# A change to a kernel

A Trainium2 kernel in raw Bass. Each change is traced through the code before it is run; then its result is given, and at the end why.

## The inputs

From the reference program:

~~~python
kernel_name = 'mk_seq_preln_d1_jaxref_r4_7e21e1'
~~~

The reference program's inputs, by name, type and shape:

~~~text
L0_attn_x: float32 [8, 512, 256]
L0_attn_Wq: float32 [256, 256]
L0_attn_Wk: float32 [256, 256]
L0_attn_Wv: float32 [256, 256]
L0_attn_Wo: float32 [256, 256]
L0_attn_norm_w: float32 [256]
L0_ffn_gate_w: float32 [256, 8]
L0_ffn_dense_1_w: float32 [8, 1024, 256]
L0_ffn_dense_1_b: float32 [8, 1024]
L0_ffn_dense_2_w: float32 [8, 256, 512]
L0_ffn_dense_2_b: float32 [8, 256]
~~~

## The kernel

This version passes the check below. Parts that the changes do not touch are left out, as marked.

~~~python
import math
from contextlib import ExitStack
import concourse.bass as bass
from concourse import mybir
ALU = mybir.AluOpType
ACT = mybir.ActivationFunctionType
AX = mybir.AxisListType.X
F32 = mybir.dt.float32
F16 = mybir.dt.float16
I32 = mybir.dt.int32
P = 128
NSEQ, L, D = 8, 512, 256
T = NSEQ * L
C = L // P
KD = D // P
NH = KD
HALF = P // 2
E, FF = 8, 512
FJ = FF // P
RT = 256
SR = RT // P
REGION = T + RT
SPARE = E * REGION
NT = 2 * T // RT + E - 1
ROW = 2 * D + 8
WORDS = ROW // 2
SX = 2.0 ** 11
SW = 2.0 ** 8
SH = 2.0 ** 8
ALPHA, LIMIT = 1.702, 9.0
SILU_MAX = ALPHA * LIMIT / (1 + math.exp(-ALPHA * LIMIT))
EPS_LN, EPS_RMS = 1e-5, 1e-6
WCH = 1024
W1COLS, W2COLS = E * KD * 2 * FF, E * FJ * D
NCH = (W1COLS + W2COLS) // WCH
CPS = NCH // NSEQ
SETUP, ROUTE_A, ROUTE_B, PLAN, WSTEPS = 12, 13, 10, 18, 4
CF = {}
_at = 0
for _name, _n in (("ident", P), ("mask", P), ("base", E), ("tie", E), ("eidx", E), ("tile", NT), ("tile_row", NT),
                  ("half", C), ("ones", E), ("low", 1), ("tok", T // P)):
    CF[_name] = (_at, _at + _n)
    _at += _n
CFN = _at
class Seq:
    def __init__(self, j, c, unroll=2):
        self.j, self.c = j, c
        self.n = unroll * j + c
        self.par = c % 2
        self.half = unroll // 2 * j + c // 2
    def upto(self, per, count=None):
        return self.n * per + (per if count is None else count)
    def upto_half(self, per):
        return self.half * per + per
class Tile(Seq):
    def __init__(self, j, c):
        super().__init__(j, c, 4)
        self.slot = c % 4
        self.turn = j + c // 4
def build_kernel(nc, x, wqkv, wo, norm_w, gate_w, we, b1, b2, cf, ch, pad, out):
    rows_dram = nc.dram_tensor("dispatched_rows", (SPARE + REGION, WORDS), I32).ap()
    with ExitStack() as ctx:
        def sb(name, shape, dt=F32):
            return ctx.enter_context(nc.sbuf_tensor(name, shape, dt))
        def sem(name):
            return ctx.enter_context(nc.semaphore(name))
# ... lines 67 to 77 left out
        xs = sb("xs", [P, 2, C, D])
        xr = sb("xr", [P, C, D])
        xhl = sb("xhl", [P, 2, C, D], F16)
        xT = sb("xT", [P, 2, KD, L], F16)
        ff = sb("ff", [P, NH * L])
        kk = sb("kk", [P, NH, L])
# ... lines 84 to 91 left out
        ots = sb("ots", [P, NH, L])
        xn2 = sb("xn2", [P, C, D])
        x2T = sb("x2T", [P, KD, L])
        rows = sb("rows", [P, 2, C, ROW], F16)
        st = sb("st", [P, C, 6])
        st2 = sb("st2", [P, C, 6])
# ... lines 98 to 113 left out
        dest = sb("dest", [P, 2, 2, C], I32)
# ... lines 115 to 123 left out
        ps = ctx.enter_context(nc.psum_tensor("ps", [P, 8, 512], F32))
        def bank(i):
            return ps[:, i, :]
        def bank16(i):
            return ps[:, i, :].bitcast(F16)
        def const(name):
            a, b = CF[name]
            return cfs[:, a:b]
        identh, upper, ones16 = chs[:, 0:P], chs[:, P:2 * P], chs[:, 2 * P:3 * P]
        ident = const("ident")
        names = """x_in0 x_in1 xr_in x2_out small_in wq_in wo_in const_in st_in0 st_in1 pads_in pad_out zero_out
            setup split_high split_low we_scaled we_high we_low
            ln1_stats ln1_mv ln1_var rstd1 xn_ready xh_ready xl_ready t1_done xT_ready kp_done qp_done vp_done
            sig_k dec_ready sig_q v_ready scan_prep scan_done mid_done rmid_done e_done q_done qt_ready re_done kt_ready
            a_done at_ready kt_done kts_ready kv_done sm_ready ot_done ots_ready sq_ready ss_done ssv_ready rms_ready
            y_done x2_ready ln2_stats ln2_mv ln2_var rstd2 xn2_ready rowhi_ready rowlo_ready x2t_done x2T_ready lg_done
            route_a wsig_ready rk_done route_b tok_ready disp0 disp1 plan_done
            xg_in0 xg_in1 xg_in2 xg_in3 tx_done xtc_ready g1_done sv_ready h_ready g2_done y_ready meta_ready w_ready added held""".split()
        S = {n: sem(n) for n in names}
        x_in, disp, st_in = ([S[f"{n}{i}"] for i in range(2)] for n in ("x_in", "disp", "st_in"))
        xg_in = [S[f"xg_in{i}"] for i in range(4)]
        rows32 = rows[:].bitcast(F32)
        rows_i = rows[:].bitcast(I32)
        wq_stage = qt[:].rearrange("p a h l -> p (a h l)")[:, 0:3 * KD * D]
        def flat(t):
            names = " ".join("abcde"[:len(t.shape) - 1])
            return t[:].rearrange(f"p {names} -> p ({names})") if len(t.shape) > 2 else t[:]
        def row_buffer(t, i):
            return t[:, i.slot // 2, i.slot % 2 * SR:(i.slot % 2 + 1) * SR]
        def xTm(i):
            return flat(xT)[:, i.par * 4 * RT:(i.par + 1) * 4 * RT].rearrange("p (q t) -> p q t", t=RT)
        def silu_of(i):
            return flat((kk, qq)[i.par]).rearrange("p (q t) -> p q t", t=RT)
        def value_of(i):
            return flat((ff, at)[i.par]).rearrange("p (q t) -> p q t", t=RT)
        def hhl(i):
            return flat((ots, xn2)[i.par]).bitcast(F16).rearrange("p (a q t) -> p a q t", a=2, t=RT)
        def y_of(i):
            return flat(x2T)[:, i.par * SR * D:(i.par + 1) * SR * D].rearrange("p (s d) -> p s d", d=D)
        block = ctx.enter_context(nc.Block())
        x_v = x.rearrange("(s p) d -> p s d", p=P)
        out_v = out.rearrange("(s p) d -> p s d", p=P)
        def wait(eng, name, value):
            if isinstance(value, int) and value <= 0:
                return
            eng.wait_ge(S[name] if isinstance(name, str) else name, value)
        def wait_apart(eng, *waits):
            for name, v in waits:
                wait(eng, name, v)
                if not isinstance(v, int):
                    eng.sem_inc(S["held"], 1)
        def pipelined(eng, first, last, one, unroll=2):
            assert (last - first + 1) % unroll == 0
            with eng.Fori(0, (last - first + 1) // unroll) as j:
                for u in range(unroll):
                    one(j, first + u)
        def stages(c):
            return [0 <= q < NSEQ for q in (c + 2, c + 1, c, c - 1)]
        def iterations(eng, one):
            for c in (-2, -1, 0):
                one(0, c)
            pipelined(eng, 1, 4, one)
            for c in range(5, NSEQ + 1):
                one(0, c)
        @block.sync
        def _(sp):
            sp.dma_start(cfs[:], cf).then_inc(S["const_in"], 16)
            sp.dma_start(xs[:, 0], x_v[:, 0:C]).then_inc(x_in[0], 16)
            sp.dma_start(chs[:], ch).then_inc(S["const_in"], 16)
            sp.dma_start(qt[:].rearrange("p a h l -> p (a h l)")[:, 0:3 * KD * D], wqkv).then_inc(S["wq_in"], 16)
            sp.dma_start(xs[:, 1], x_v[:, C:2 * C]).then_inc(x_in[1], 16)
            sp.dma_start(wos[:], wo).then_inc(S["wo_in"], 16)
            sp.dma_start(nws[:], norm_w).then_inc(S["wo_in"], 16)
            sp.dma_start(gws[:], gate_w).then_inc(S["small_in"], 16)
            sp.dma_start(b1s[:], b1).then_inc(S["small_in"], 16)
            for p in range(2):
                sp.dma_start(vv[p:p + 1].rearrange("p a c d -> p (a c d)"), b2).then_inc(S["small_in"], 16)
            sp.dma_start(pads[:], pad).then_inc(S["pads_in"], 16)
            sp.dma_start(xr[:], x_v[:, 0:C]).then_inc(S["xr_in"], 16)
            sp.wait_ge(S["pads_in"], 16)
            sp.dma_start(rows_dram[SPARE:SPARE + RT, :].rearrange("(s p) n -> p s n", p=P), pads[:]).then_inc(S["pad_out"], 16)
            sp.wait_ge(S["setup"], 1)
            sp.dma_start(out_v[:, T // P:T // P + SR, :], resets[:, 0:SR * D].rearrange("p (s d) -> p s d", d=D)).then_inc(S["zero_out"], 16)
            def weights_in(m, slot):
                wait_apart(sp, ("we_low", m - 1))
                sp.dma_start(wst[:, slot], we[:, bass.ds(m * WCH, WCH)]).then_inc(st_in[slot], 16)
            weights_in(0, 0)
            weights_in(1, 1)
            def one(j, c):
                b = Seq(j, c)
                if 0 <= c:
                    for q in range(CPS if c < NSEQ - 1 else CPS - 2):
                        weights_in(b.n * CPS + 2 + q, (CPS * c + q) % 2)
                    wait_apart(sp, ("x2_ready", b.upto(C)))
                    sp.dma_start(out_v[:, bass.ds(b.n * C, C)], xr[:]).then_inc(S["x2_out"], 16)
                if c + 3 < NSEQ:
                    a = Seq(j, c + 3)
                    wait_apart(sp, ("xl_ready", b.upto(1, 2)),
                                   ("ss_done", b.upto(1)))
                    sp.dma_start(xs[:, a.par], x_v[:, bass.ds(a.n * C, C)]).then_inc(x_in[a.par], 16)
                if 0 <= c < NSEQ - 1:
                    wait_apart(sp, ("x2_out", b.upto(16)), ("xn2_ready", b.upto(C)))
                    a = Seq(j, c + 1)
                    sp.dma_start(xr[:], x_v[:, bass.ds(a.n * C, C)]).then_inc(S["xr_in"], 16)
            one(0, -1)
            one(0, 0)
            pipelined(sp, 1, 4, one)
            for c in range(5, NSEQ):
                one(0, c)
            sp.wait_ge(S["plan_done"], PLAN)
            for e in range(E):
                row = sp.value_load(plani[0:1, 2, e:e + 1], min_val=0, max_val=SPARE - RT)
                sp.dma_start(rows_dram[bass.ds(row, RT), :].rearrange("(s p) n -> p s n", p=P), pads[:]).then_inc(S["pad_out"], 16)
            sp.wait_ge(S["pad_out"], 16 * (E + 1))
            for i in range(2):
                sp.wait_ge(disp[i], 16 * 2 * C * NSEQ // 2)
            def tile_in(j, c):
                i = Tile(j, c)
                wait_apart(sp, ("tx_done", i.upto(1, -3)),
                               ("meta_ready", i.upto(2, -6)))
                row = sp.value_load(roff[0:1, bass.ds(i.n, 1)], min_val=0, max_val=SPARE)
                sp.dma_start(row_buffer(rows_i, i), rows_dram[bass.ds(row, RT), :].rearrange("(s p) n -> p s n", p=P)).then_inc(xg_in[i.slot], 16)
            for c in range(7):
                tile_in(0, c)
            pipelined(sp, 7, NT - 1, tile_in, 4)
            sp.wait_ge(S["x2_out"], 16 * NSEQ)
            sp.wait_ge(S["zero_out"], 16)
            sp.wait_ge(S["added"], 32 * NT)
        @block.tensor
        def _(pe):
            def chunk(c):
                return slice(c * P, (c + 1) * P)
            def transposed_x(b, part):
                wait(pe, "xT_ready", b.upto(2, 0))
                wait(pe, "x2_ready", b.upto(C, -C))
                wait(pe, ("xh_ready", "xl_ready")[part], b.upto(1))
                for k in range(KD):
                    for c in range(C):
                        mm = pe.transpose(bank16(part)[:, k * L + c * P:k * L + (c + 1) * P],
                                          xhl[:, part, c, k * P:(k + 1) * P], identh)
                mm.then_inc(S["t1_done"], 1)
            def three(o, lhs, rhs):
                terms = [(k, a, c) for k in range(KD) for a, c in ((0, 0), (0, 1), (1, 0))]
                for n, (k, a, c) in enumerate(terms):
                    mm = pe.matmul(o, lhs(a, k), rhs(c, k), start=n == 0, stop=n == len(terms) - 1)
                return mm
            def project_heads(b, which, name):
                for h in range(NH):
                    if which == 1:
                        wait(pe, "v_ready", b.upto(2, h - 1))
                        if h == 0:
                            wait(pe, "xT_ready", b.upto(2))
                    else:
                        wait(pe, "sig_k", b.upto(2 * NH, 2 * h + 2))
                    three(bank(2 + h), lambda a, k: wp[:, a, which, k, h * P:(h + 1) * P],
                          lambda a, k: xT[:, a, k, :]).then_inc(S[name], 1)
            def project_v(b):
                for pair in range(2):
                    wait(pe, "q_done", b.upto(NH, pair + 1))
                    for c in range(2 * pair, 2 * pair + 2):
                        mm = three(bank(2 + pair)[:, c % 2 * D:(c % 2 + 1) * D],
                                   lambda a, k: xT[:, a, k, chunk(c)], lambda a, k: wp[:, a, 2, k, :])
                    mm.then_inc(S["vp_done"], 1)
            def scores(b):
                wait(pe, "kt_ready", b.upto(1))
                wait(pe, "qt_ready", b.upto(1))
                wait(pe, "ssv_ready", b.upto(1, 0))
                wait(pe, "route_b", b.upto(ROUTE_B, 2 - 2 * ROUTE_B))
                for h in range(NH):
                    for c in range(C):
                        mm = pe.matmul(bank(4 + h)[:, chunk(c)], kk[:, h, chunk(c)], qt[:, b.par, h, chunk(c)],
                                       start=True, stop=True)
                    mm.then_inc(S["a_done"], 1)
            def keys(b):
                for h in range(NH):
                    wait(pe, "sq_ready", b.upto(NH, h + 1 - NH))
                    for c in range(C - 1):
                        mm = pe.transpose(bank(6 + h)[:, chunk(c)], kk[:, h, chunk(c)], ident)
                    mm.then_inc(S["kt_done"], 1)
            def states(b):
                wait(pe, "at_ready", b.upto(2 * NH))
                wait(pe, "kts_ready", b.upto(NH))
                wait(pe, "v_ready", b.upto(2))
                for h in range(NH):
                    for c in range(C - 1):
                        mm = pe.matmul(bank(4 + h)[:, chunk(c)], kTs[:, h, c, :], vv[:, b.par, c, h * P:(h + 1) * P],
                                       start=True, stop=True)
                mm.then_inc(S["kv_done"], 1)
            def outputs(b):
                wait(pe, "sm_ready", b.upto(5))
                for h in range(NH):
                    for c in range(C):
                        mm = pe.matmul(bank(6 + h)[:, chunk(c)], vv[:, b.par, c, h * P:(h + 1) * P], at[:, h, c, :],
                                       start=True, stop=c == 0)
                        if c:
                            mm = pe.matmul(bank(6 + h)[:, chunk(c)], sm[:, c - 1, h, :], qt[:, b.par, h, chunk(c)],
                                           start=False, stop=True)
                    mm.then_inc(S["ot_done"], 1)
            def squares(b):
                wait(pe, "sq_ready", b.upto(NH))
                for c in range(C):
                    for h in range(NH):
                        mm = pe.matmul(bank(4)[:, c:c + 1], xs[:, 1 - b.par].rearrange("p c d -> p (c d)")[:, h * L + c * P:h * L + (c + 1) * P],
                                       const("ones")[:, 0:1], start=h == 0, stop=h == NH - 1)
                mm.then_inc(S["ss_done"], 1)
            def mixed(b, last):
                if not last:
                    wait(pe, "xT_ready", b.upto(2, 4))
                wait(pe, "x2T_ready", b.upto(KD, 0))
                for c in range(C):
                    for h in range(NH):
                        mm = pe.matmul(bank(c // 2)[:, c % 2 * D:(c % 2 + 1) * D], ots[:, h, chunk(c)], wos[:, h, :],
                                       start=h == 0, stop=h == NH - 1)
                    if c % 2:
                        mm.then_inc(S["y_done"], 1)
            def transposed_x2(b, last):
                wait(pe, "xn2_ready", b.upto(C))
                if not last:
                    wait(pe, "xT_ready", b.upto(2, 6))
                for k in range(KD):
                    for c in range(C):
                        mm = pe.transpose(bank(k)[:, chunk(c)], xn2[:, c, k * P:(k + 1) * P], ident)
                    mm.then_inc(S["x2t_done"], 1)
            def gates(b, last=False):
                wait(pe, "x2T_ready", b.upto(KD))
                if not last:
                    wait(pe, "sm_ready", b.upto(5, 10))
                for c in range(C):
                    for k in range(KD):
                        mm = pe.matmul(bank(5)[:, c * E:(c + 1) * E], x2T[:, k, chunk(c)], gws[:, k, :],
                                       start=k == 0, stop=k == KD - 1)
                mm.then_inc(S["lg_done"], 1)
            def ranks(b):
                wait(pe, "route_a", b.upto(ROUTE_A))
                for c in range(C):
                    for d in range(c + 1):
                        mm = pe.matmul(bank(5)[:, 64 + c * E:64 + (c + 1) * E], upper if d == c else ones16, msel[:, d, :],
                                       start=d == 0, stop=d == c)
                for d in range(C):
                    mm = pe.matmul(bank(5)[:, 128:128 + E], ones16, msel[:, d, :], start=d == 0, stop=d == C - 1)
                mm.then_inc(S["rk_done"], 1)
            def one(j, c):
                n, p, m, r = stages(c)
                a1, a, b, z = (Seq(j, c + 2 - q) for q in range(4))
                if r:
                    transposed_x2(z, last=not p)
                if p:
                    project_heads(a, 1, "kp_done")
                if r:
                    gates(z, last=not m)
                if m:
                    outputs(b)
                if r:
                    ranks(z)
                if p:
                    project_heads(a, 0, "qp_done")
                if m:
                    squares(b)
                    mixed(b, last=not p)
                if p:
                    project_v(a)
                    scores(a)
                    keys(a)
                if n:
                    transposed_x(a1, 0)
                if p:
                    states(a)
                if n:
                    transposed_x(a1, 1)
            pe.wait_ge(S["const_in"], 32)
            pe.wait_ge(S["small_in"], 64)
            pe.wait_ge(S["split_low"], 1)
            pe.wait_ge(S["setup"], SETUP)
            iterations(pe, one)
            def tile_transposed(i):
                wait(pe, xg_in[i.slot], i.turn * 16 + 16)
                wait(pe, "xtc_ready", i.upto(1, -1))
                for part in range(2):
                    for k in range(KD):
                        for s in range(SR):
                            mm = pe.transpose(bank16(4 + i.par)[:, (2 * part + k) * RT + s * P:(2 * part + k) * RT + (s + 1) * P],
                                              row_buffer(rows, i)[:, s, part * D + k * P:part * D + (k + 1) * P], identh)
                mm.then_inc(S["tx_done"], 1)
            def up(i, e):
                pe.wait_ge(S["xtc_ready"], i.upto(1))
                for j in range(FJ):
                    wait(pe, "sv_ready", i.upto(2 * FJ, 2 * j + 2 - 2 * FJ))
                    for g in range(2):
                        terms = [(k, a, c) for k in range(KD) for a, c in ((0, 0), (0, 1), (1, 0))]
                        for n, (k, a, c) in enumerate(terms):
                            lhs = wes[:, a, bass.ds(e * (KD * 2 * FF) + (k * 2 * FF + g * FF + j * P), P)]
                            mm = pe.matmul(bank(j)[:, g * RT:(g + 1) * RT], lhs, xTm(i)[:, 2 * c + k, :],
                                           start=n == 0, stop=n == len(terms) - 1)
                    mm.then_inc(S["g1_done"], 1)
            def down(i, e):
                pe.wait_ge(S["h_ready"], i.upto(4))
                wait(pe, "y_ready", i.upto(SR, -SR))
                for s in range(SR):
                    o = bank(6 + i.par)[:, s * D:(s + 1) * D]
                    pe.matmul(o, ones2[0:2, :], b2s[0:2, bass.ds(e * D, D)], start=True, stop=False)
                    for j in range(FJ):
                        for a, c in ((0, 0), (1, 0), (0, 1)):
                            rhs = wes[:, c, bass.ds(e * (FJ * D) + (W1COLS + j * D), D)]
                            mm = pe.matmul(o, hhl(i)[:, a, j, s * P:(s + 1) * P], rhs, start=False, stop=j == FJ - 1 and (a, c) == (0, 1))
                mm.then_inc(S["g2_done"], 1)
            def tile(j, c, t=True, u=True, d=True):
                i = Tile(j, c)
                if t:
                    tile_transposed(Tile(j, c + 1))
                if u:
                    up(i, pe.value_load(etab[0:1, bass.ds(i.n, 1)], min_val=0, max_val=E - 1))
                if d:
                    z = Tile(j, c - 1)
                    down(z, pe.value_load(etab[0:1, bass.ds(z.n, 1)], min_val=0, max_val=E - 1))
            tile(0, -1, u=False, d=False)
            tile(0, 0, d=False)
            for c in range(1, 5):
                tile(0, c)
            pipelined(pe, 5, NT - 3, tile, 4)
            tile(0, NT - 2)
            tile(0, NT - 1, t=False)
            tile(0, NT, t=False, u=False)
        @block.scalar
        def _(act):
            act.wait_ge(S["wq_in"], 16)
            act.activation(wq_stage, wq_stage, ACT.Copy, scale=SW).then_inc(S["split_high"], 1)
            act.wait_ge(S["split_high"], 1)
            act.activation(wp[:, 0].rearrange("p q k d -> p (q k d)"), wq_stage, ACT.Copy).then_inc(S["split_high"], 1)
            def split_weights(b, q, slot):
                m = b.n * CPS + q
                act.wait_ge(st_in[slot], (CPS * b.j + (CPS * b.c + q) // 2) * 16 + 16)
                act.activation(wst[:, slot], wst[:, slot], ACT.Copy, scale=SW).then_inc(S["we_scaled"], 1)
                act.wait_ge(S["we_scaled"], m + 1)
                act.activation(wes[:, 0, bass.ds(m * WCH, WCH)], wst[:, slot], ACT.Copy).then_inc(S["we_high"], 1)
            def high(a):
                wait(act, "xn_ready", a.upto(C))
                wait(act, "t1_done", a.upto(2, -1))
                act.activation(xhl[:, 0], xs[:, a.par], ACT.Copy).then_inc(S["xh_ready"], 1)
            def one(j, c):
                n, p, m, r = stages(c)
                a1, a, b, z = (Seq(j, c + 2 - q) for q in range(4))
                slot = lambda q: (CPS * c + q) % 2
                if r:
                    for k in range(KD):
                        act.wait_ge(S["x2t_done"], z.upto(KD, k + 1))
                        wait(act, "lg_done", z.upto(1, 0))
                        act.activation(x2T[:, k], bank(k), ACT.Copy).then_inc(S["x2T_ready"], 1)
                if p:
                    for h in range(NH):
                        act.wait_ge(S["kp_done"], a.upto(NH, h + 1))
                        if h == 0:
                            wait(act, "kt_ready", a.upto(1, 0))
                        act.activation(ff[:, h * L:(h + 1) * L], bank(2 + h), ACT.Sigmoid, scale=1 / (SX * SW)).then_inc(S["sig_k"], 1)
                        wait(act, "kt_done", a.upto(NH, 0))
                        act.activation(kk[:, h], bank(2 + h), ACT.Sigmoid, scale=-1 / (SX * SW)).then_inc(S["sig_k"], 1)
                    act.wait_ge(S["sig_k"], a.upto(2 * NH))
                    act.activation(ff[:], ff[:], ACT.Sigmoid).then_inc(S["dec_ready"], 1)
                if m:
                    split_weights(b, 0, slot(0))
                    sq = xs[:, 1 - b.par].rearrange("p c d -> p (c d)")
                    for h in range(NH):
                        act.wait_ge(S["ot_done"], b.upto(NH, h + 1))
                        wait(act, "y_done", b.upto(2, 0))
                        act.activation(ots[:, h], bank(6 + h), ACT.Copy).then_inc(S["ots_ready"], 1)
                        act.activation(sq[:, h * L:(h + 1) * L], bank(6 + h), ACT.Square).then_inc(S["sq_ready"], 1)
                if r:
                    act.wait_ge(S["route_a"], z.upto(ROUTE_A))
                    for i, sign in enumerate((1, -1)):
                        act.activation(wsig[:, i], rc[:, 6], ACT.Sigmoid, scale=sign / SX).then_inc(S["wsig_ready"], 1)
                if p:
                    for h in range(NH):
                        act.wait_ge(S["qp_done"], a.upto(NH, h + 1))
                        wait(act, "qt_ready", a.upto(1, 0))
                        act.activation(qq[:, h], bank(2 + h), ACT.Sigmoid, scale=1 / (SX * SW)).then_inc(S["sig_q"], 1)
                if m:
                    for q in range(1, CPS):
                        split_weights(b, q, slot(q))
                if p:
                    for pair in range(2):
                        act.wait_ge(S["vp_done"], a.upto(2, pair + 1))
                        act.activation(vv[:, a.par, 2 * pair:2 * pair + 2].rearrange("p c d -> p (c d)"), bank(2 + pair), ACT.Copy,
                                       scale=1 / (SX * SW)).then_inc(S["v_ready"], 1)
                if n:
                    wait(act, "xn_ready", a1.upto(C))
                    wait(act, "t1_done", a1.upto(2, -1))
                    act.activation(xhl[:, 0], xs[:, a1.par], ACT.Copy).then_inc(S["xh_ready"], 1)
                if p:
                    for h in range(NH):
                        wait(act, "kt_done", a.upto(NH, h + 1))
                        act.activation(kTs[:, h], bank(6 + h)[:, 0:(C - 1) * P].rearrange("p (c t) -> p c t", t=P),
                                       ACT.Copy).then_inc(S["kts_ready"], 1)
                if n:
                    for part in range(2):
                        wait(act, "t1_done", a1.upto(2, part + 1))
                        wait(act, "vp_done", a1.upto(2, 0))
                        act.activation(xT[:, part], bank16(part).rearrange("p (k t) -> p k t", t=L), ACT.Copy)\
                            .then_inc(S["xT_ready"], 1)
                if m:
                    act.wait_ge(S["xn2_ready"], b.upto(C))
                    wait(act, disp[b.par], b.half * (2 * C * 16))
                    act.activation(rows[:, b.par, :, 0:D], xn2[:], ACT.Copy).then_inc(S["rowhi_ready"], 1)
            act.wait_ge(S["setup"], SETUP)
            for c in range(-2, 3):
                one(0, c)
            pipelined(act, 3, 4, one)
            for c in range(5, NSEQ + 1):
                one(0, c)
            def tile(j, c, t=True, u=True):
                i = Tile(j, c)
                if t:
                    a = Tile(j, c + 1)
                    act.wait_ge(S["tx_done"], a.upto(1))
                    wait(act, "g1_done", a.upto(FJ, -FJ))
                    act.activation(xTm(a), bank16(4 + a.par).rearrange("p (q t) -> p q t", t=RT), ACT.Copy).then_inc(S["xtc_ready"], 1)
                if u:
                    e = act.value_load(etab[0:1, bass.ds(i.n, 1)], min_val=0, max_val=E - 1)
                    wait(act, "h_ready", i.upto(4, -4))
                    for q in range(FJ):
                        act.wait_ge(S["g1_done"], i.upto(FJ, q + 1))
                        act.activation(silu_of(i)[:, q, :], bank(q)[:, 0:RT], ACT.Silu, bias=b1s[:, bass.ds(e * 2 * FJ + q, 1)],
                                       scale=ALPHA / (SX * SW)).then_inc(S["sv_ready"], 1)
                        act.activation(value_of(i)[:, q, :], bank(q)[:, RT:2 * RT], ACT.Identity,
                                       bias=b1s[:, bass.ds(e * 2 * FJ + (FJ + q), 1)],
                                       scale=SH / (ALPHA * SX * SW)).then_inc(S["sv_ready"], 1)
            tile(0, -1, u=False)
            tile(0, 0)
            for c in range(1, 5):
                tile(0, c)
            pipelined(act, 5, NT - 3, tile, 4)
            tile(0, NT - 2)
            tile(0, NT - 1, t=False)
        @block.vector
        def _(dve):
            def row_stats(b, src, st_, mv_, stats_sem, mv_sem):
                for c in range(C):
                    dve.bn_stats(st_[:, c, :], src[:, c, :]).then_inc(S[stats_sem], 1)
                wait_apart(dve, (S[stats_sem], b.upto(C)))
                for c in range(C):
                    dve.bn_aggr(mv_[:, c, :], st_[:, c, :]).then_inc(S[mv_sem], 1)
            def stats1(a):
                dve.wait_ge(x_in[a.par], a.upto_half(16))
                row_stats(a, xs[:, a.par], st, mv1, "ln1_stats", "ln1_mv")
            def normalise1(a):
                dve.wait_ge(S["rstd1"], a.upto(1))
                for c in range(C):
                    dve.tensor_scalar(xs[:, a.par, c], xs[:, a.par, c], mv1[:, c, 0:1], rs1[:, c:c + 1], ALU.subtract, ALU.mult)\
                        .then_inc(S["xn_ready"], 1)
            def low1(a):
                dve.wait_ge(S["xh_ready"], a.upto(1))
                wait(dve, "t1_done", a.upto(2, 0))
                dve.tensor_tensor(xhl[:, 1], xs[:, a.par], xhl[:, 0], ALU.subtract).then_inc(S["xl_ready"], 1)
            def decays(a):
# ... lines 576 to 593 left out
            def keys_queries(a):
                for h in range(NH):
                    dve.wait_ge(S["sig_q"], a.upto(NH, h + 1))
                    dve.scalar_tensor_tensor(out=qq[:, h], in0=bank(2 + h), scalar=1 / (SX * SW), in1=qq[:, h],
                                             op0=ALU.mult, op1=ALU.mult).then_inc(S["q_done"], 1)
                dve.wait_ge(S["q_done"], a.upto(NH))
                dve.wait_ge(S["e_done"], a.upto(1))
                dve.tensor_tensor(flat(qt)[:, a.par * NH * L:(a.par + 1) * NH * L], flat(qq), ff[:], ALU.mult).then_inc(S["qt_ready"], 1)
                dve.wait_ge(S["qt_ready"], a.upto(1))
                dve.reciprocal(ff[:], ff[:]).then_inc(S["re_done"], 1)
            def masks(b):
                wait(dve, "ot_done", b.upto(NH, 0))
                m = const("mask")
                for h in range(NH):
                    dve.wait_ge(S["a_done"], b.upto(NH, h + 1))
                    sc = bank(4 + h).rearrange("p (c t) -> p c t", t=P)
                    dve.tensor_tensor(at[0:HALF, h], sc[0:HALF], m[0:HALF].unsqueeze(1).broadcast_to((HALF, C, P)), ALU.mult)\
                        .then_inc(S["at_ready"], 1)
                    dve.tensor_tensor(at[HALF:P, h, :, HALF:P], sc[HALF:P, :, HALF:P],
                                      m[HALF:P, HALF:P].unsqueeze(1).broadcast_to((HALF, C, HALF)), ALU.mult).then_inc(S["at_ready"], 1)
            def states(b):
                dve.wait_ge(S["kv_done"], b.upto(1))
                kv = ps[:, 4:4 + NH, :]
                g = lambda c: gg[:, :, c:c + 1].broadcast_to((P, NH, P))
                dve.tensor_tensor(sm[:, 0], kv[:, :, 0:P], g(0), ALU.mult).then_inc(S["sm_ready"], 1)
                for c in (1, 2):
                    dve.wait_ge(S["sm_ready"], b.upto(5, 2 * c - 1))
                    dve.tensor_tensor(smt[:], kv[:, :, c * P:(c + 1) * P], sm[:, c - 1], ALU.add).then_inc(S["sm_ready"], 1)
                    dve.wait_ge(S["sm_ready"], b.upto(5, 2 * c))
                    dve.tensor_tensor(sm[:, c], smt[:], g(c), ALU.mult).then_inc(S["sm_ready"], 1)
            def over_experts(v):
                return v.unsqueeze(2).broadcast_to((P, C, E))
            def over_tokens(v):
                return v.unsqueeze(1).broadcast_to((P, C, E))
            def chain(name, z, per):
                k = [0]
                def step(ins, hold=True):
                    ins.then_inc(S[name], 1)
                    k[0] += 1
                    if hold:
                        dve.wait_ge(S[name], z.upto(per, k[0]) if z else k[0])
                    return k[0]
                return step, k
            def route_a(z):
                dve.wait_ge(S["lg_done"], z.upto(1))
                step, k = chain("route_a", z, ROUTE_A)
                logits = bank(5)[:, 0:C * E].rearrange("p (c e) -> p c e", e=E)
                for n, src in ((0, logits), (1, rt[:, 2])):
                    step(dve.tensor_reduce(rc[:, 2 * n], src, AX, ALU.max))
                    step(dve.tensor_tensor(rt[:, 0], src, over_experts(rc[:, 2 * n]), ALU.is_equal))
                    step(dve.tensor_tensor(rt[:, 0], rt[:, 0], over_tokens(const("tie")), ALU.mult))
                    step(dve.tensor_reduce(rc[:, 2 * n + 1], rt[:, 0], AX, ALU.max))
                    step(dve.tensor_tensor(rt[:, 1 + 2 * n], rt[:, 0], over_experts(rc[:, 2 * n + 1]), ALU.is_equal))
                    if n == 0:
                        step(dve.scalar_tensor_tensor(out=rt[:, 2], in0=rt[:, 1], scalar=-3e38, in1=logits, op0=ALU.mult, op1=ALU.add))
                step(dve.tensor_tensor(rc[:, 6], rc[:, 0], rc[:, 2], ALU.subtract), hold=False)
                step(dve.tensor_tensor(msel[:], rt[:, 1], rt[:, 3], ALU.add), hold=False)
                assert k[0] == ROUTE_A
            def route_b(z):
                dve.wait_ge(S["rk_done"], z.upto(1))
                step, k = chain("route_b", z, ROUTE_B)
                rank = bank(5)[:, 64:64 + C * E].rearrange("p (c e) -> p c e", e=E)
                step(dve.tensor_tensor(rt[:, 4], rank, over_tokens(cnt[:]), ALU.add))
                step(dve.tensor_tensor(cnt[:], cnt[:], bank(5)[:, 128:128 + E], ALU.add))
                for n in range(2):
                    step(dve.tensor_tensor(rt[:, 5], rt[:, 4], rt[:, 1 + 2 * n], ALU.mult))
                    step(dve.tensor_reduce(rc[:, 4 + n], rt[:, 5], AX, ALU.add))
                step(dve.tensor_copy(dest[:, z.par], rc[:, 4:6]), hold=False)
                dve.wait_ge(S["wsig_ready"], z.upto(2))
                words = rows32[:, z.par]
                step(dve.tensor_scalar(words[:, :, D + 3], rc[:, 1], -1.0, float(E), ALU.mult, ALU.add), hold=False)
                step(dve.tensor_scalar(words[:, :, D + 1], wsig[:, 1], 1 / (SH * SW), None, ALU.mult))
                step(dve.scalar_tensor_tensor(out=words[:, :, D + 2], in0=wsig[:, 0], scalar=1 / (SH * SW), in1=words[:, :, D + 1],
                                              op0=ALU.mult, op1=ALU.subtract), hold=False)
                assert k[0] == ROUTE_B
            def residual(b):
                dve.wait_ge(S["rms_ready"], b.upto(1))
                dve.wait_ge(S["xr_in"], b.upto(16))
                for c in range(C):
                    if c % 2 == 0:
                        dve.wait_ge(S["y_done"], b.upto(2, c // 2 + 1))
                    dve.scalar_tensor_tensor(out=xr[:, c], in0=bank(c // 2)[:, c % 2 * D:(c % 2 + 1) * D], scalar=rms[:, c:c + 1],
                                             in1=xr[:, c], op0=ALU.mult, op1=ALU.add).then_inc(S["x2_ready"], 1)
            def normalise2(b):
                dve.wait_ge(S["rstd2"], b.upto(1))
                wait(dve, "x2t_done", b.upto(KD, 0))
                wait(dve, "rowlo_ready", b.upto(1, 0))
                for c in range(C):
                    dve.tensor_scalar(xn2[:, c], xr[:, c], mv2[:, c, 0:1], rs2[:, c:c + 1], ALU.subtract, ALU.mult)\
                        .then_inc(S["xn2_ready"], 1)
            def one(j, c):
                n, p, m, r = stages(c)
                a1, a, b, z = (Seq(j, c + 2 - q) for q in range(4))
                if m:
                    states(b)
                if n:
                    stats1(a1)
                if r:
                    route_a(z)
                if p:
                    decays(a)
                if r:
                    route_b(z)
                if m:
                    dve.wait_ge(S["ss_done"], b.upto(1))
                    dve.tensor_scalar(ssv[:], bank(4)[:, 0:C], 1 / D, EPS_RMS, ALU.mult, ALU.add).then_inc(S["ssv_ready"], 1)
                if p:
                    keys_queries(a)
                if n:
                    normalise1(a1)
                if m:
                    residual(b)
                if m:
                    dve.wait_ge(S["x2_ready"], b.upto(C))
                    row_stats(b, xr, st2, mv2, "ln2_stats", "ln2_mv")
                if p:
                    masks(a)
                if n:
                    low1(a1)
                if m:
                    normalise2(b)
            step, k = chain("setup", None, 0)
            step(dve.memset(resets[:], 0.0), hold=False)
            step(dve.memset(at[HALF:P, :, :, 0:HALF], 0.0), hold=False)
            step(dve.memset(ones2[:], SW), hold=False)
            dve.wait_ge(S["const_in"], 32)
            dve.wait_ge(S["small_in"], 64)
            dve.wait_ge(S["wo_in"], 32)
            step(dve.tensor_copy(cnt[:], const("base")), hold=False)
            for h in range(NH):
                step(dve.tensor_scalar(wos[:, h], wos[:, h], nws[:, h:h + 1], None, ALU.mult), hold=False)
            b1v = b1s[:].rearrange("p (e g j) -> p e g j", g=2, j=FJ)
            step(dve.tensor_scalar(b1v[:, :, 0], b1v[:, :, 0], ALPHA, None, ALU.mult), hold=False)
            step(dve.tensor_scalar(b1v[:, :, 1], b1v[:, :, 1], 1.0, SH / ALPHA, ALU.add, ALU.mult), hold=False)
            b2v = flat(vv)[0:2, :]
            step(dve.tensor_scalar(b2v, b2v, SH, None, ALU.mult))
            step(dve.tensor_copy(b2s[:], b2v))
            step(dve.scalar_tensor_tensor(out=b2s[:], in0=b2s[:], scalar=cfs[0:2, CF["low"][0]:CF["low"][1]], in1=b2v,
                                          op0=ALU.mult, op1=ALU.add), hold=False)
            dve.wait_ge(S["zero_out"], 16)
            step(dve.memset(resets[:, 0:1], 0.0), hold=False)
            assert k[0] == SETUP
            dve.wait_ge(S["split_high"], 2)
            dve.tensor_tensor(wp[:, 1].rearrange("p q k d -> p (q k d)"), wq_stage, wp[:, 0].rearrange("p q k d -> p (q k d)"),
                              ALU.subtract).then_inc(S["split_low"], 1)
            iterations(dve, one)
            step, k = chain("plan_done", None, 0)
            ptile = flat(x2T)[:, 0:3 * NT * E].rearrange("p (a t e) -> p a t e", a=3, e=E)
            cols = lambda v: v.unsqueeze(1).broadcast_to((P, NT, E))
            tiles = lambda v: v.unsqueeze(2).broadcast_to((P, NT, E))
# ... lines 744 to 793 left out
        def _(pool):
            pool.wait_ge(S["const_in"], 32)
            def rstd(b, mv_, var_sem, out_, out_sem, mv_sem):
                wait_apart(pool, (S[mv_sem], b.upto(C)))
                pool.tensor_scalar(pw[:, 0], mv_[:, :, 1], EPS_LN, None, ALU.add).then_inc(S[var_sem], 1)
                pool.wait_ge(S[var_sem], b.upto(2, 1))
                pool.tensor_tensor(pw[:, 1], pw[:, 0], const("half"), ALU.pow).then_inc(S[var_sem], 1)
                wait_apart(pool, (S[var_sem], b.upto(2)))
                pool.tensor_scalar(out_[:], pw[:, 1], SX, None, ALU.mult).then_inc(S[out_sem], 1)
            def one(j, c):
                n, p, m, r = stages(c)
                a1, a, b, z = (Seq(j, c + 2 - q) for q in range(4))
                if r:
                    wait_apart(pool, ("rowhi_ready", z.upto(1)))
                    pool.tensor_tensor(rows[:, z.par, :, D:2 * D], xn2[:], rows[:, z.par, :, 0:D], ALU.subtract).then_inc(S["rowlo_ready"], 1)
                    at_ = CF["tok"][0]
                    pool.tensor_copy(rows_i[:, z.par, :, D], cfs[:].bitcast(I32)[:, bass.ds(z.n * C + at_, C)]).then_inc(S["tok_ready"], 1)
                if n:
                    rstd(a1, mv1, "ln1_var", rs1, "rstd1", "ln1_mv")
                def low_parts(q):
                    m, slot = b.n * CPS + q, (CPS * c + q) % 2
                    pool.wait_ge(S["we_high"], m + 1)
                    pool.tensor_tensor(wes[:, 1, bass.ds(m * WCH, WCH)], wst[:, slot], wes[:, 0, bass.ds(m * WCH, WCH)],
                                       ALU.subtract).then_inc(S["we_low"], 1)
                if m:
                    low_parts(0)
                if r:
                    wait_apart(pool, ("route_b", z.upto(ROUTE_B)), ("rowlo_ready", z.upto(1)), ("tok_ready", z.upto(1)))
                    for c_ in range(C):
                        for i in range(2):
                            pool.indirect_dma_start(rows_dram, bass.IndirectOffsetOnAxis(ap=dest[:, z.par, i, c_:c_ + 1], axis=0),
                                                    rows_i[:, z.par, c_, :], None).then_inc(disp[z.par], 16)
                if m:
                    pool.wait_ge(S["ssv_ready"], b.upto(1))
                    pool.tensor_tensor(rms[:], ssv[:], const("half"), ALU.pow).then_inc(S["rms_ready"], 1)
                if p:
                    pool.wait_ge(S["re_done"], a.upto(1))
                    pool.tensor_tensor(flat(kk), flat(kk), ff[:], ALU.mult).then_inc(S["kt_ready"], 1)
                if m:
                    for q in range(1, CPS):
                        low_parts(q)
                    rstd(b, mv2, "ln2_var", rs2, "rstd2", "ln2_mv")
            iterations(pool, one)
            pool.wait_ge(S["plan_done"], PLAN)
            pool.wait_ge(S["x2_out"], 16 * NSEQ)
            pool.wait_ge(S["zero_out"], 16)
            def tile(j, c, u=True, d=True):
                i, z = Tile(j, c), Tile(j, c - 1)
                if u:
# ... lines 843 to 847 left out
                    pool.wait_ge(S["meta_ready"], i.upto(2))
                    ef = pt[:, 0, bass.ds(i.n, 1)].broadcast_to((P, SR))
                    same, w = wrow[:, i.slot, 0], wrow[:, i.slot, 1]
                    pool.tensor_tensor(same, m[:, :, 2], ef, ALU.subtract).then_inc(S["w_ready"], 1)
# ... lines 852 to 857 left out
                if d:
                    wait_apart(pool, ("y_ready", z.upto(SR)),
                                     ("added", z.upto(32, 0)))
                    for s in range(SR):
                        pool.indirect_dma_start(out, bass.IndirectOffsetOnAxis(ap=token[:, z.slot, s:s + 1], axis=0),
                                                y_of(z)[:, s], None, compute_op=ALU.add).then_inc(S["added"], 16)
            tile(0, 0, d=False)
# ... lines 865 to 870 left out
def constants():
# ... lines 872 to 874 left out
    def put(name, v):
        a, b = CF[name]
        cf[:, a:b] = v
# ... lines 878 to 883 left out
    put("tile_row", np.arange(NT) * RT - SPARE)
    put("half", -0.5)
    put("ones", 1.0)
    put("low", -1.0 * (p[:, None] == 1))
# ... lines 888 to 894 left out
def kernel(L0_attn_x, L0_attn_Wq, L0_attn_Wk, L0_attn_Wv, L0_attn_Wo, L0_attn_norm_w, L0_ffn_gate_w,
# ... lines 896 to 899 left out
    def halves(w):
        return np.asarray(w).T.reshape(KD, P, D).transpose(1, 0, 2)
# ... lines 902 to 914 left out
    args = [nc.dram_tensor(n, a.shape, mybir.dt.from_np(a.dtype), kind="ExternalInput").ap() for n, a in arrays.items()]
    args.append(nc.dram_tensor("out", (T + RT, D), F32, kind="ExternalOutput").ap())
    build_kernel(nc, *args)
    got = run_bass_kernel_spmd(nc, [arrays], core_ids=[0]).results[0]["out"]
    return got[0:T].reshape(NSEQ, L, D)
~~~

## The check

Each version is built for the chip and then run in the instruction-level simulator with its race detector on. The run must end, and the outputs must be finite and agree with the reference within bounds. A version can fail by a data race, a semaphore race, a deadlock, NaN or inf, wrong values, a read of memory that it has not written, or a refusal by the build. The simulator fills memory that was never written with NaN and refuses most reads of bytes that still belong to an earlier tile.

## Change 1, to the kernel above

~~~diff
--- before.py
+++ after.py
@@ -211,16 +211,20 @@
             weights_in(1, 1)
             def one(j, c):
                 b = Seq(j, c)
-                if 0 <= c:
-                    for q in range(CPS if c < NSEQ - 1 else CPS - 2):
+                def weights(q):
+                    if 0 <= c and c * CPS + q + 2 < NCH:
                         weights_in(b.n * CPS + 2 + q, (CPS * c + q) % 2)
-                    wait_apart(sp, ("x2_ready", b.upto(C)))
-                    sp.dma_start(out_v[:, bass.ds(b.n * C, C)], xr[:]).then_inc(S["x2_out"], 16)
+                weights(0)
                 if c + 3 < NSEQ:
                     a = Seq(j, c + 3)
                     wait_apart(sp, ("xl_ready", b.upto(1, 2)),
                                    ("ss_done", b.upto(1)))
                     sp.dma_start(xs[:, a.par], x_v[:, bass.ds(a.n * C, C)]).then_inc(x_in[a.par], 16)
+                if 0 <= c:
+                    wait_apart(sp, ("x2_ready", b.upto(C)))
+                    sp.dma_start(out_v[:, bass.ds(b.n * C, C)], xr[:]).then_inc(S["x2_out"], 16)
+                weights(1)
+                weights(2)
                 if 0 <= c < NSEQ - 1:
                     wait_apart(sp, ("x2_out", b.upto(16)), ("xn2_ready", b.upto(C)))
                     a = Seq(j, c + 1)
@@ -382,14 +386,15 @@
                     mixed(b, last=not p)
                 if p:
                     project_v(a)
+                if n:
+                    transposed_x(a1, 0)
+                if p:
                     scores(a)
                     keys(a)
                 if n:
-                    transposed_x(a1, 0)
+                    transposed_x(a1, 1)
                 if p:
                     states(a)
-                if n:
-                    transposed_x(a1, 1)
             pe.wait_ge(S["const_in"], 32)
             pe.wait_ge(S["small_in"], 64)
             pe.wait_ge(S["split_low"], 1)
@@ -459,6 +464,11 @@
                 wait(act, "xn_ready", a.upto(C))
                 wait(act, "t1_done", a.upto(2, -1))
                 act.activation(xhl[:, 0], xs[:, a.par], ACT.Copy).then_inc(S["xh_ready"], 1)
+            def transposed(a, part):
+                wait(act, "t1_done", a.upto(2, part + 1))
+                wait(act, "vp_done", a.upto(2, 0))
+                act.activation(xT[:, part], bank16(part).rearrange("p (k t) -> p k t", t=L), ACT.Copy)\
+                    .then_inc(S["xT_ready"], 1)
             def one(j, c):
                 n, p, m, r = stages(c)
                 a1, a, b, z = (Seq(j, c + 2 - q) for q in range(4))
@@ -468,6 +478,8 @@
                         act.wait_ge(S["x2t_done"], z.upto(KD, k + 1))
                         wait(act, "lg_done", z.upto(1, 0))
                         act.activation(x2T[:, k], bank(k), ACT.Copy).then_inc(S["x2T_ready"], 1)
+                    wait(act, disp[z.par], z.half * (2 * C * 16))
+                    act.activation(rows[:, z.par, :, 0:D], xn2[:], ACT.Copy).then_inc(S["rowhi_ready"], 1)
                 if p:
                     for h in range(NH):
                         act.wait_ge(S["kp_done"], a.upto(NH, h + 1))
@@ -507,21 +519,15 @@
                     wait(act, "xn_ready", a1.upto(C))
                     wait(act, "t1_done", a1.upto(2, -1))
                     act.activation(xhl[:, 0], xs[:, a1.par], ACT.Copy).then_inc(S["xh_ready"], 1)
+                if n:
+                    transposed(a1, 0)
                 if p:
                     for h in range(NH):
                         wait(act, "kt_done", a.upto(NH, h + 1))
                         act.activation(kTs[:, h], bank(6 + h)[:, 0:(C - 1) * P].rearrange("p (c t) -> p c t", t=P),
                                        ACT.Copy).then_inc(S["kts_ready"], 1)
                 if n:
-                    for part in range(2):
-                        wait(act, "t1_done", a1.upto(2, part + 1))
-                        wait(act, "vp_done", a1.upto(2, 0))
-                        act.activation(xT[:, part], bank16(part).rearrange("p (k t) -> p k t", t=L), ACT.Copy)\
-                            .then_inc(S["xT_ready"], 1)
-                if m:
-                    act.wait_ge(S["xn2_ready"], b.upto(C))
-                    wait(act, disp[b.par], b.half * (2 * C * 16))
-                    act.activation(rows[:, b.par, :, 0:D], xn2[:], ACT.Copy).then_inc(S["rowhi_ready"], 1)
+                    transposed(a1, 1)
             act.wait_ge(S["setup"], SETUP)
             for c in range(-2, 3):
                 one(0, c)
@@ -706,10 +712,10 @@
                 if m:
                     dve.wait_ge(S["x2_ready"], b.upto(C))
                     row_stats(b, xr, st2, mv2, "ln2_stats", "ln2_mv")
-                if p:
-                    masks(a)
                 if n:
                     low1(a1)
+                if p:
+                    masks(a)
                 if m:
                     normalise2(b)
             step, k = chain("setup", None, 0)
~~~

### Trace

1. Hunks in order.
 - Sync `one`: `weights(q)` replaces the loop (`wst`, `st_in`, `we_low`). The `xs` load now comes before the `x2_out` store, and `weights(1)`, `weights(2)` follow the store.
 - PE `one`: `transposed_x(a1, 0)` (bank 0) moves ahead of `scores`/`keys`, and part 1 (bank 1) ahead of `states`.
 - ACT: new helper `transposed`. The `rows[..., 0:D]` copy moves from the end of iteration c (`b`) into the `if r` block (`z`), losing its `xn2_ready` wait. The `xT` part 0 copy now precedes `kTs`.
 - DVE: `low1(a1)` precedes `masks(a)`.

2. Weight chunks. NCH = (16384+8192)/1024 = 24 and CPS = 3. Is each chunk loaded once? c=0 gives m=2,3,4. c=4 gives m=14,15,16. c=7 gives q=0, m=23, while q=1 gives 24, which `c * CPS + q + 2 < NCH` rejects. Inside the loop c is 1 or 2, so the test is always true. Slot (3c+q)%2 equals m%2, since m = 3n+2+q and n differs from c by an even number. `("we_low", m - 1)` proves chunk m-2 left that slot, so each `st_in` has one DMA in flight. This closes.

3. Can sync deadlock? `weights(0)` at c needs `we_low` 3c+1, from `low_parts(0)` of iteration c. Its chunk 3c was loaded by `weights(1)` of c-1, after `x2_ready` of c-1. Chunk 3c+1 comes from `weights(2)` of c-1, needing `we_low` 3c, the end of pool iteration c-1. Chunk 3c+2 comes from `weights(0)` itself. The `xs` load waits `ss_done` c+1, from PE `squares` of iteration c, which needs no store from sync. No cycle appears.

4. Does the earlier `xs` load lose an order it had from `x2_ready`? For seq c+3 the buffer is par (c+1)%2. Its last users are seq c+1's `xh`, `low1`, then ACT's Square into `xs[:, 1 - b.par]` and PE's `squares`. `xl_ready` c+2 covers the first two and `ss_done` c+1 the rest. At c=-1 the values are 1 and 0. This closes by those two waits.

5. PE banks 0 and 1. `transposed_x(a1)` waits `x2_ready` 4(c+1), so DVE `residual(b)` has read both banks. It also waits `xT_ready` 2(c+2), so the previous ACT copies are complete. Does the ACT write to `xT` overtake `project_v(a)`? `wait(act, "vp_done", a1.upto(2, 0))` is 2(c+2), which includes seq c+1. Closed.

6. Cycle among PE, ACT and DVE. Part 0 needs `xh_ready`: ACT after `v_ready` and `xn_ready`, with DVE `normalise1` before any `masks`. `low1` needs only `xh_ready` and old `t1_done`. `masks` needs `a_done`, which PE issues after part 0. Part 1 needs `xl_ready`, now before `masks` on DVE. `states` needs `at_ready` and `kts_ready`; ACT's part 0 copy waits only t1_done 2n+1, already issued. Hence no loop. Scores in banks 4, 5 still wait `ssv_ready` and `route_b`.

7. Moved high-row copy: is `xn2` ready without its wait? ACT waits `x2t_done` z.upto(KD, 2), and PE's `transposed_x2` waited `xn2_ready` z.upto(C), so the order is transitive. Overwriting `xn2` in `normalise2(b)` waits `rowlo_ready` c, and the pool waited `rowhi_ready` for it. Counts: ACT iterations 1..8 give z=0..7, eight increments.

8. Reuse of `rows[:, z.par]`: the wait is `z.half * 128`. At c=3, z=2, half=1, disp[0] ≥128, the eight dispatches of seq 0. At c=7, z=6, half=3, 384, which is seqs 0, 2, 4. Dispatches of z follow `rowhi_ready`, so no other increments can meet it. Pool's low and token writes follow `rowhi_ready`; DVE's `words` writes follow `wsig_ready`, issued by ACT after the copy. Closed for `rows`.

9. What else did the old position of the `disp` wait order? `route_b` writes `step(dve.tensor_copy(dest[:, z.par], rc[:, 4:6]), hold=False)` before `dve.wait_ge(S["wsig_ready"], z.upto(2))`. `dest[:, z.par]` is the offset operand of `pool.indirect_dma_start` for seq z-2. Formerly ACT waited `disp` for z at the end of iteration c-1. The later `x2T_ready` then carried it through PE `gates` (`lg_done`) to DVE. Now the `x2T` copies precede the `disp` wait, so `x2T_ready` carries only the wait for z-1, the other parity.

10. Does another path replace it? In iterations with p, DVE runs `decays(a)` before `route_b`; its lines are left out, and only there could a wait on ACT's later `sig_k`/`dec_ready` stand. At c=7, p is false, since c+1 = 8. DVE then runs `states(7)` (`kv_done`, from PE iteration 6), `route_a(6)` (`lg_done`) and `route_b(6)` (`rk_done`). PE before `ranks(6)` waits `xn2_ready`, `x2T_ready`, `sm_ready`, `route_a`: none follows ACT's disp[0] ≥384. ACT's iteration 6 waited disp[1] ≥256, which is seqs 1 and 3. So the completion of seq 4's dispatch is not ordered before the write of `dest[:, 0]`. At c=8, z=7 against seq 5 is the same.

11. Is the offset read part of the in-flight DMA? Pool issue itself is ordered: `rms_ready` of iteration 5 follows the indirect starts and DVE waits it in `residual(5)`. The Trainium skill on DMA says SWDGE descriptors are computed by GpSimd Q7 cores, and that the ordering an author has is the completion semaphore. If offsets are consumed only at descriptor generation and Pool retires it in order, the write is safe. If the access lasts until the DMA completes, nothing orders it. The Trainium skill does not say when the offsets are released.

12. Remaining operands: `ACT.Copy` into F16 SBUF rows and PSUM reads by ACT are as legal as before; no new name lacks a writer.

13. Weighing: deadlock, counts, banks and `rows` reuse close. The one lost order is `dest[:, z.par]` at iterations 7 and 8, where only DMA completion would close it. The forecast is a data race reported between DVE's `dest` write and the earlier indirect DMA's offset read, with a pass nearly as likely if offsets count as read at issue.

Verdict before the run: it fails with a data race (chance of passing: 47 in 100).

### Result

The version failed with a data race.

~~~text
RaceCondition: Single-core race (core 0)
WRITE(dest) without proper synchronization with prior op READ(dest) that updates disp0 to 272, but this WRITE only waited on disp0 >= 256.
Prior Instruction I-8811 :  PL DMACopy out=[dt.int32@dispatched_rows_set:[[260, 39168], [1, 260]]] in=[dt.int32@rows_set:[[2080, 128], [1, 260]], dt.int32@dest_set:[[16, 128], [1, 1]], R[Pool_last_index_8809]] queue=qPoolDynamic mode=Copy oob_is_err=True cce_op=AluOpType.bypass single_packet=False ant_dge_precooked=False  update:S[disp0]+=16
Current Instruction I-8115 : DVE TensorCopy wait:S[route_b]>=66 out=[dt.int32@dest_set:[[16, 128], [1, 8]]] in=[dt.float32@rc_set+16:[[32, 128], [1, 8]]]  update:S[route_b]++1
~~~

## Trying a fix

Steps 9 and 10 found this: I-8115, waiting `route_b` >= 66, is seq 6's `dest` write; I-8811, reaching 272, is seq 4's first dispatch. The `dest` write needs `disp0` >= 384 before it. Hoisting ACT's wait above the `x2T` copies supplies this for iterations 7 and 8.

~~~diff
--- before.py
+++ after.py
@@ -475,9 +475,9 @@
                 slot = lambda q: (CPS * c + q) % 2
                 if r:
+                    wait(act, disp[z.par], z.half * (2 * C * 16))
                     for k in range(KD):
                         act.wait_ge(S["x2t_done"], z.upto(KD, k + 1))
                         wait(act, "lg_done", z.upto(1, 0))
                         act.activation(x2T[:, k], bank(k), ACT.Copy).then_inc(S["x2T_ready"], 1)
-                    wait(act, disp[z.par], z.half * (2 * C * 16))
                     act.activation(rows[:, z.par, :, 0:D], xn2[:], ACT.Copy).then_inc(S["rowhi_ready"], 1)
                 if p:
~~~

`x2T_ready` now follows the full count for seq z-2, and `gates`, `lg_done` and `route_a` carry it to the `dest` write. The high-row copy keeps its new place and its wait. The awaited dispatches were issued in pool iteration c-2, so no cycle appears, and those of seq z still follow `rowhi_ready`. What remains is a second race hidden by the stop at iteration 7, in the tail or tile phase; the other moved lines trace clean, so a pass is likely. Chance of passing: 88 in 100.

The patched version passed the check.

The run confirms that the order reaches `dest`; nothing ran on a chip. The patch cures the fault but adds more order than needed: the `x2T` copies, `gates` and `route_a` also wait for the dispatches. A DVE wait on `disp[z.par]` for the same count just before the `dest` write would be narrower; it was not tried. No hunk was tested alone.

## Why change 1 failed

The checker's rule: a write of `dest` must be ordered after completion of the indirect DMA that reads it. Before the change, ACT's `disp` wait at the end of iteration c-1 supplied that. Harm on a chip is unclear: Pool issue is ordered, because `residual` waits `rms_ready`, raised after the indirect starts. By the Trainium skill on DMA, Q7 cores build the descriptors.

The trace in hindsight. The forecast was right, and steps 9 and 10 decided it.

Step 6 is false in "waits only t1_done 2n+1": `transposed` also waits `vp_done`, at 2(c+2). PE issues `project_v` first, so its conclusion stands.

Step 10 left open the iterations with `p`, where `decays` is left out. That the first report came in iteration 7 fits a wait there that orders the earlier ones, though the line is not shown. Step 11's doubt is settled for the checker: the offset read lasts until the `disp` increment. For the chip it stays open.

The second site named, z = 7 against sequence 5, was not reported, since the run stopped at the first; the patched version's wait covers it too.

To carry over. When a semaphore wait moves later on one engine, list every buffer whose reuse was ordered through that engine's following increments, not just the buffer beside the wait. Test the last pipeline trips, where skipped stages drop substitute waits.
